# A change to a kernel

A Trainium2 kernel in raw Bass. Each change is traced through the code before it is run; then its result is given, and at the end why.

## The inputs

From the reference program:

~~~python
kernel_name = 'mk_sandwich_d1_jaxref_r8_1482c4'
_drawn_inputs = setup_inputs
def setup_inputs(seed: int=0):
    np.random.seed(seed)
    _w = jnp.asarray
    def _L0_attn_setup():
        import jax, jax.numpy as jnp
        import numpy as np
        B, N, E = (2, 256, 256)
        H, D = (16, 128)
        BASE = 10000.0
        def rope(t, offset=0):
            d = t.shape[-1]
            pos = jnp.arange(t.shape[1], dtype=jnp.float32) + offset
            inv = BASE ** (-jnp.arange(0, d, 2, dtype=jnp.float32) / d)
            ang = pos[:, None] * inv[None, :]
            cos = jnp.cos(ang)[None, :, None, :]
            sin = jnp.sin(ang)[None, :, None, :]
            t1, t2 = (t[..., :d // 2], t[..., d // 2:])
            return jnp.concatenate([t1 * cos - t2 * sin, t2 * cos + t1 * sin], axis=-1)
        key = jax.random.key(seed)
        ks = jax.random.split(key, 6)
        s = lambda k, shape, fan: jax.random.normal(k, shape, jnp.float32) / np.sqrt(fan)
        return {'x': jax.random.normal(ks[0], (B, N, E), jnp.float32), 'Wq': s(ks[1], (H * D, E), E), 'Wkv': s(ks[2], (2 * D, E), E), 'Wkvh': s(ks[3], (2 * H, E), E), 'Wg': s(ks[4], (2 * H, E), E), 'Wout': s(ks[5], (E, H * D), H * D)}
    _L0_attn_in = _L0_attn_setup()
    def _L0_ffn_setup():
        import jax, jax.numpy as jnp
        import numpy as np
        GROUP_SIZE = 64
        def ternary_quant(w_fp32, g=GROUP_SIZE):
            w = w_fp32.astype(jnp.bfloat16)
            w_g = w.reshape(-1, g)
            scale = jnp.clip(jnp.mean(jnp.abs(w_g), axis=-1, keepdims=True), 1e-08, None)
            q = jnp.clip(jnp.round(w_g / scale), -1, 1)
            w_hat = (q * scale).reshape(w.shape)
            return w + jax.lax.stop_gradient(w_hat - w)
        def rms_norm(x):
            eps = jnp.finfo(x.dtype).eps.astype(jnp.float32)
            xf = x.astype(jnp.float32)
            inv = jax.lax.rsqrt(jnp.mean(xf * xf, axis=-1, keepdims=True) + eps)
            return (xf * inv).astype(x.dtype)
        key = jax.random.key(seed)
        k1, k2, k3 = jax.random.split(key, 3)
        B, S, D = (2, 256, 256)
        H = 4 * D
        x = jax.random.normal(k1, (B, S, D), dtype=jnp.float32).astype(jnp.bfloat16)
        w_gate_up = jax.random.normal(k2, (2 * H, D), dtype=jnp.float32) * 0.02
        w_proj = jax.random.normal(k3, (D, H), dtype=jnp.float32) * 0.02
        return {'x': x, 'w_gate_up': w_gate_up, 'w_proj': w_proj}
    _L0_ffn_in = _L0_ffn_setup()
    _d = {'L0_attn_x': _L0_attn_in['x'], 'L0_attn_Wq': _L0_attn_in['Wq'], 'L0_attn_Wkv': _L0_attn_in['Wkv'], 'L0_attn_Wkvh': _L0_attn_in['Wkvh'], 'L0_attn_Wg': _L0_attn_in['Wg'], 'L0_attn_Wout': _L0_attn_in['Wout'], 'L0_ffn_w_gate_up': _L0_ffn_in['w_gate_up'], 'L0_ffn_w_proj': _L0_ffn_in['w_proj']}
    _x0 = _d['L0_attn_x']
    _d['L0_attn_x'] = jax.random.normal(jax.random.fold_in(jax.random.key(seed), 1), (16, 256, 256), dtype=_x0.dtype)
    del _x0
    return _d
def setup_inputs(seed=0):
    import zlib
    import numpy as np
    out = dict(_drawn_inputs(seed))
    spreads = {}
    factors = {}
    for name, (base, spread) in spreads.items():
        noise = np.random.default_rng([zlib.crc32(name.encode()), seed]).standard_normal(out[name].shape)
        drawn = base * np.exp(spread * noise) if base else spread * noise
        out[name] = jnp.asarray(drawn.astype(out[name].dtype))
    for name, factor in factors.items():
        out[name] = (out[name] * factor).astype(out[name].dtype)
    return out
~~~

## The kernel

This version passes the check below. Parts that the changes do not touch are left out, as marked.

~~~python
from contextlib import ExitStack
import numpy as np
import concourse.bass as bass
from concourse import mybir
F32 = mybir.dt.float32
F32R = mybir.dt.float32r
BF16 = mybir.dt.bfloat16
ACT = mybir.ActivationFunctionType
ALU = mybir.AluOpType
AX = mybir.AxisListType
P = 128
BATCH, N, E = 16, 256, 256
H, D = 16, 128
FF = 4 * E
GROUP = 64
LN_EPS = 1e-5
RMS_EPS = float(np.finfo(np.float32).eps)
ROPE_BASE = 10000.0
NT = N // P
ET = E // P
TILES = BATCH * NT
HP = 2
PAIRS = H // HP
STEPS = BATCH * PAIRS
FT = FF // P
MASKED = -1e30
ARENA = 15360
LAG = dict(project=0, cos=0, swap=0, key=0, rope=1, score=1, softmax=2, turn=3, value=4, out=5)
# ... lines 29 to 35 stand in the diff
             store=6, values=6, values_hi=7, values_lo=7, vh_late=7)
TAIL = dict(copy=5, stats=7, invert=9, norm_a=11, norm_b=12, add=14)
TAIL_LAST = dict(copy=5, stats=6, invert=6, norm_a=7, norm_b=7, add=7)
FLAG = dict(stats=0, norm=1, turn=1, up=2, sum=3, down=3, z=3, out=4)
FDRAIN = FLAG["out"]
FLEAD = 8
UNIT0 = dict(stats=1, invert=2, norm=3, turn=4, split=4, split_lo=5, up=PAIRS + 1, multiply=PAIRS + 2)
FSTART = PAIRS + 1
FC = 2
WSTEP = dict(cast=5, sum=6, scale=7, above=9, below=10, decide=14, sign=16, change=17, finish=18, turn=23, copy=23,
             store_chunk=23, next_load=13)
CHUNKS = 6
ROUND = 2 * PAIRS
ROWS_STEP = 1
# ... lines 50 to 52 left out
def sandwich_kernel(nc, x, wq, wkv, wkvh, wg, wout, wgu, wproj, rope, out):
    ctx = ExitStack()
    with ctx:
        def sb(name, shape, dt=F32):
            return ctx.enter_context(nc.sbuf_tensor(name, shape, dt))
        def sem(name):
            return ctx.enter_context(nc.semaphore(name))
        X = sb("X", [P, TILES, E])
        wq_hi = sb("wq_hi", [P, ET, H, D], F32R)
        wq_lo = sb("wq_lo", [P, ET, H, D], F32R)
        wkv_hi = sb("wkv_hi", [P, ET, 2 * D], F32R)
        wkv_lo = sb("wkv_lo", [P, ET, 2 * D], F32R)
        whg_hi = sb("whg_hi", [P, ET, P], F32R)
        whg_lo = sb("whg_lo", [P, ET, P], F32R)
        wo_hi = sb("wo_hi", [P, H, E], F32R)
        wo_lo = sb("wo_lo", [P, H, E], F32R)
        tables = sb("tables", [P, 4, N])
        ident = sb("ident", [P, P])
# ... lines 71 to 76 left out
        xt_hi = [sb(f"xt_hi{i}", [P, ET, N], F32R) for i in range(2)]
        xt_lo = [sb(f"xt_lo{i}", [P, ET, N], F32R) for i in range(2)]
        vals_hi = [sb(f"vals_hi{i}", [P, NT, D], F32R) for i in range(2)]
        vals_lo = [sb(f"vals_lo{i}", [P, NT, D], F32R) for i in range(2)]
        vh_col = [sb(f"vh_col{i}", [P, NT, 2 * H]) for i in range(2)]
# ... lines 82 to 90 left out
        def carve(*shape):
            n = int(np.prod(shape))
            a = arena[:, used[0]:used[0] + n]
            used[0] += n
            assert used[0] <= ARENA
            if len(shape) == 2:
                a = a.rearrange("p (a b) -> p a b", b=shape[1])
            return a
        rope_at = used[0]
        q_rot = [carve(HP, N) for _ in range(2)]
        q_cos = [carve(HP, N) for _ in range(2)]
        q_swap = [carve(HP, N) for _ in range(2)]
        kh_all = [carve(HP, N) for _ in range(4)]
        y_at = used[0]
        y_sb = carve(NT, E)
        y_norm = carve(NT, E)
        T_at = used[0]
        T = [carve(HP, 3 * P) for _ in range(2)]
        k_head = [carve(HP, N) for _ in range(2)]
        front_at_word = used[0]
# ... lines 111 to 117 stand in the diff
        small = carve(128)
        w_stage_at = used[0]
        w_stage = carve(FF)
        w_words = [carve(FF // 2) for _ in range(4)]
        w_bf, w_signs, w_other, w_tern = (a.bitcast(BF16) for a in w_words)
        keys_at = used[0]
        keys = [carve(N) for _ in range(2)][::-1]
        carve(N)
        w_small = carve(64)
        small3 = carve(64)
        used[0] = y_at
        stage_kv = carve(2, E)
        stage_hg = carve(E)
        QF = 4
        stage_q0 = spare[:, 0:QF * E].rearrange("p (h e) -> p h e", e=E)
        used[0] = w_stage_at
        stage_q1 = carve(H - QF, E)
        assert used[0] <= keys_at
        stage_o = X[:, TILES // 2:, :].rearrange("p t e -> p (t e)").rearrange("p (t c) -> p t c", t=ET)
# ... lines 137 to 140 left out
        w_final = [carve(FF // 2) for _ in range(CHUNKS)]
# ... lines 142 to 145 left out
        hid = [carve(FT, N) for _ in range(2)]
        x2n = [carve(NT, E) for _ in range(2)]
        assert used[0] <= y_at
        used[0] = T_at
        sig = [carve(FC * N) for _ in range(2)]
        zn = [carve(NT, E) for _ in range(2)]
        assert used[0] <= front_at_word
        used[0] = front_at_word
        squares = [carve(FT, N)]
        used[0] = w_stage_at
        squares.append(carve(FT, N))
        res = [spare[:, i * NT * E:(i + 1) * NT * E].rearrange("p (t e) -> p t e", e=E) for i in range(2)]
        x2_hi, x2_lo = xt_hi, xt_lo
# ... lines 159 to 183 left out
        kh_dram = nc.dram_tensor("kh_rows", [BATCH, H, N], F32, kind="Internal").ap()
        psum = ctx.enter_context(nc.psum_tensor("psum", [P, 8, 512], F32))
        bank = [psum[:, i, :] for i in range(8)]
        Q_BANK, O_BANK, Y_BANK, F_BANK = bank[0], bank[5], bank[6], bank[7]
        S_BANK, PT_BANK = bank[1:3], bank[3:5]
        Z_BANK = [bank[4], bank[6]]
        heads = lambda ap, n: ap.rearrange("p (h n) -> p h n", n=n)
        consts = sem("consts")
        zeroed = sem("zeroed")
        tables_in = sem("tables_in")
        x_first, x_second, x_half, x_rest = (sem(f"x_{k}") for k in ("first", "second", "half", "rest"))
        w_in = {k: sem(f"w_in_{k}") for k in ("q0", "q1", "kv", "hg", "o")}
        w_turned, w_hi_done, w_lo_done = sem("w_turned"), sem("w_hi_done"), sem("w_lo_done")
        ln1_stats, ln1_aggr, ln1_eps, ln1_inv, ln1_biased, ln1_done = (
            sem(f"ln1_{k}") for k in ("stats", "aggr", "eps", "inv", "biased", "done"))
        xt_turned, xt_hi_done, xt_lo_done = sem("xt_turned"), sem("xt_hi_done"), sem("xt_lo_done")
        kg_ready, k_swapped, k_cos_done, k_sin_done, k_ready = (
            sem(k) for k in ("kg_ready", "k_swapped", "k_cos_done", "k_sin_done", "k_ready"))
        gate_exp, gate_one, decay_done, coef_done, kvw_done, cum_done = (
# ... lines 203 to 208 stand in the diff
        ln2_done, x1_done = sem("ln2_done"), sem("x1_done")
        ln1_neg, ln2_neg = sem("ln1_neg"), sem("ln2_neg")
        q_ready, q_swapped, q_cosined, q_sined, q_roped = (
            sem(k) for k in ("q_ready", "q_swapped", "q_cosined", "q_sined", "q_roped"))
        kh_in = [sem(f"kh_in{i}") for i in range(4)]
        k_scaled = sem("k_scaled")
        s_ready, s_max, p_exp, p_inv, p_ready = (
            sem(k) for k in ("s_ready", "s_max", "p_exp", "p_inv", "p_ready"))
        pt_ready, pt_hi_done, pt_lo_done, o_ready, o_hi_done, o_lo_done, y_added = (
            sem(k) for k in ("pt_ready", "pt_hi_done", "pt_lo_done", "o_ready", "o_hi_done", "o_lo_done", "y_added"))
        wt_rows, wt_in, wt_stored, wt_back = (sem(f"wt_{k}") for k in ("rows", "in", "stored", "back"))
        wt_cast, wt_summed, wt_scaled, wt_above, wt_compared, wt_decided, wt_signed, wt_changed, wt_done, wt_turned, wt_copied = (
            sem(f"wt_{k}") for k in ("cast", "summed", "scaled", "above", "compared", "decided", "signed", "changed", "done",
                                     "turned", "copied"))
        wgu_placed, wpr_placed = sem("wgu_placed"), sem("wpr_placed")
        x2_stats, x2_aggr, x2_eps, x2_neg, x2_inv, x2_biased, x2_norm, x2_turned, x2_hi_done, x2_lo_done = (
            sem(f"x2_{k}") for k in ("stats", "aggr", "eps", "neg", "inv", "biased", "norm", "turned", "hi_done",
                                     "lo_done"))
        gate_ready, up_ready, gate_silu, h_ready, h_squared, ht_hi_done, ht_lo_done = (
            sem(k) for k in ("gate_ready", "up_ready", "gate_silu", "h_ready", "h_squared", "ht_hi_done", "ht_lo_done"))
        h_added, h_summed, sum_ready, z_floored, z_ready = (
            sem(k) for k in ("h_added", "h_summed", "sum_ready", "z_floored", "z_ready"))
        z_stats, z_aggr, z_eps, z_neg, z_inv, z_biased, z_norm, res_done = (
            sem(k) for k in ("z_stats", "z_aggr", "z_eps", "z_neg", "z_inv", "z_biased", "z_norm", "res_done"))
        tile_done = sem("tile_done")
        stored = [sem(f"stored{i}") for i in range(2)]
        block = ctx.enter_context(nc.Block())
        def at_least(eng, s, value):
            if not (isinstance(value, int) and value <= 0):
                eng.wait_ge(s, value)
# ... lines 239 to 243 left out
        def front_at(g0, s, stage):
            if g0 == 0 and FIRST.get(stage) == s:
                return PAIRS
            if g0 + 2 * PAIRS < STEPS and AHEAD.get(stage) == s:
                return g0 + 2 * PAIRS
            if 0 < g0 and g0 + PAIRS < STEPS and FRONT.get(stage) == s:
                return g0 + PAIRS
# ... lines 251 to 264 left out
        def chunks_done(c0, of=1):
# ... lines 266 to 302 left out
        FIRST_BANK = S_BANK[1]
        last_turn = {b: max(i for i, other in enumerate(turn_banks) if other == b) + 1 for b in turn_banks}
        turns = [("kv", wkv_hi, wkv_lo), ("hg", whg_hi, whg_lo)]
        turns += [(("q", 2 * i), wq_hi, wq_lo) for i in range(H // 2)]
        turns += [(("o", 2 * i), wo_hi, wo_lo) for i in range(H // 2)]
        turns = [(*a, b, max([i + 1 for i in range(n) if turn_banks[i] == b], default=0))
                 for n, (a, b) in enumerate(zip(turns, turn_banks))]
        def turn_target(what, w):
            if what == "kv":
                return w[:, :, :], lambda b: b.rearrange("p (k c) -> p k c", k=ET)
            if what == "hg":
                return w[:, :, 0:4 * H], lambda b: b[:, 0:ET * 4 * H].rearrange("p (k c) -> p k c", k=ET)
            kind, h = what
            if kind == "q":
                return w[:, :, h:h + 2, :], lambda b: b.rearrange("p (k h d) -> p k h d", k=ET, h=2)
# ... lines 318 to 325 left out
        def _(sp):
# ... lines 327 to 330 left out
            sp.dma_start(stage_hg[0:2 * H, :], wkvh).then_inc(w_in["hg"], 16)
            sp.dma_start(stage_hg[2 * H:4 * H, :], wg).then_inc(w_in["hg"], 16)
# ... lines 333 to 336 left out
            sp.dma_start(stage_q1, q_rows[:, QF:H, :]).then_inc(w_in["q1"], 16)
# ... lines 338 to 344 left out
            def store_kh(c0, par):
                row = kh_flat[bass.ds(address(c0 * (H * N // PAIRS)), H * N)]
                sp.wait_ge(cum_done, c0 + PAIRS)
                sp.dma_start(row.rearrange("(h n) -> h n", n=N), kv_cum[par][0:H, :]).then_inc(kh_stored, 16)
            def spread_kh(g0, p):
# ... lines 350 to 352 left out
                row = kh_flat[bass.ds(address(g * (H * N // PAIRS)), HP * N)]
# ... lines 354 to 360 left out
            def batch(g0, par, steps):
                for s in range(steps):
# ... lines 363 to 367 left out
                    c0 = front_at(g0, s, "store")
# ... lines 369 to 371 left out
                    if isinstance(g0, int) and g0 == 0 and s >= ROWS_STEP and s < ROWS_STEP + CHUNKS:
                        c = min(1 + s - ROWS_STEP, CHUNKS - 1)
                        o, i_ = rows_dram[1 + s - ROWS_STEP], pr_rows[c - (CHUNKS - ET)] if c >= CHUNKS - ET else gu_rows[c]
                        if c < CHUNKS - ET:
# ... lines 376 to 410 left out
        def _(pool):
            nc.gpsimd.memset(minus_half[:, :], -0.5).then_inc(zeroed, 1)
            nc.gpsimd.memset(ident[:, :], 0.0).then_inc(zeroed, 1)
# ... lines 414 to 418 left out
            for m in (ident, ident_bf):
# ... lines 420 to 530 left out
            def place_down(g0, s):
                c = place_at(g0, s, PLACE_POOL)
                if c is not None:
                    j = c - (CHUNKS - ET)
# ... lines 535 to 558 left out
            def batch(g0, par, steps):
                for s in range(steps):
# ... lines 561 to 565 left out
                    c0 = front_at(g0, s, "invert")
# ... lines 567 to 571 left out
                    c0 = front_at(g0, s, "key_sin")
                    if c0 is not None:
                        key_sin(c0)
                    c0 = front_at(g0, s, "key_rope")
# ... lines 576 to 594 left out
        def _(pe):
            def three_passes(o, pairs_hi_lo, start=True, stop=True, skip=False):
                passes = [ab for ah, al, bh, bl in pairs_hi_lo for ab in ((ah, bh), (ah, bl), (al, bh))]
                for i, (a, b) in enumerate(passes):
                    last = nc.tensor.matmul(o, a, b, start=start and i == 0, stop=stop and i == len(passes) - 1,
                                            skip_group_check=skip)
                return last
            def turn_weight(i):
# ... lines 603 to 608 left out
                if kind == "kv":
                    blocks = [(b[:, (k * 2 + t) * P:(k * 2 + t + 1) * P], stage_kv[:, t, k * P:(k + 1) * P])
                              for k in range(ET) for t in range(2)]
                elif kind == "hg":
                    blocks = [(b[:, k * 4 * H:(k + 1) * 4 * H], stage_hg[0:4 * H, k * P:(k + 1) * P]) for k in range(ET)]
                elif kind == "q":
                    stage, first = (stage_q0, what[1]) if what[1] < QF else (stage_q1, what[1] - QF)
                    blocks = [(b[:, (k * 2 + j) * P:(k * 2 + j + 1) * P], stage[:, first + j, k * P:(k + 1) * P])
                              for k in range(ET) for j in range(2)]
                else:
                    blocks = [(b[:, (j * ET + t) * P:(j * ET + t + 1) * P],
                               stage_o[:, t, (what[1] + j) * D:(what[1] + j + 1) * D])
                              for j in range(2) for t in range(ET)]
                for o, i_ in blocks:
                    n = i_.shape[0]
                    last = nc.tensor.transpose(o, i_, ident[0:n, 0:n])
                last.then_inc(w_turned, 1)
            def turn_x(c0, par):
                at_least(pe, vh_copied, c0)
                if c0 == 0:
                    for t in range(NT):
                        pe.wait_ge(ln1_done, (t + 1) * (PAIRS // NT))
                        for k in range(ET):
                            last = nc.tensor.transpose(FIRST_BANK[:, k * N + t * P:k * N + (t + 1) * P],
                                                       xn[:, t, k * P:(k + 1) * P], ident[:, :])
                    last.then_inc(xt_turned, PAIRS)
# ... lines 635 to 638 left out
                for k in range(ET):
                    for t in range(NT):
                        last = nc.tensor.transpose(F_BANK[:, k * N + t * P:k * N + (t + 1) * P],
                                                   xn[:, t, k * P:(k + 1) * P], ident[:, :])
                last.then_inc(xt_turned, PAIRS)
            def project_keys(c0, par):
                pe.wait_ge(xt_lo_done, c0 + PAIRS)
                xs = [(xt_hi[par][:, k, :], xt_lo[par][:, k, :]) for k in range(ET)]
                three_passes(F_BANK[:, 0:N], [(wkv_hi[:, k, 0:D], wkv_lo[:, k, 0:D], *xs[k]) for k in range(ET)])
                three_passes(F_BANK[:, N:2 * N], [(whg_hi[:, k, :], whg_lo[:, k, :], *xs[k]) for k in range(ET)])\
                    .then_inc(kg_ready, PAIRS)
            def first_keys():
                halves = ((F_BANK[:, 0:N], wkv_hi, wkv_lo, slice(0, D)), (F_BANK[:, N:2 * N], whg_hi, whg_lo, slice(0, P)))
                pe.wait_ge(w_lo_done, 2)
                pe.wait_ge(xt_hi_done, PAIRS)
                for i, (o, hi, lo, c) in enumerate(halves):
                    for k in range(ET):
                        nc.tensor.matmul(o, hi[:, k, c], xt_hi[0][:, k, :], start=i == 0 and k == 0, stop=False,
                                         skip_group_check=True)
                        nc.tensor.matmul(o, lo[:, k, c], xt_hi[0][:, k, :], start=False, stop=False, skip_group_check=True)
                pe.wait_ge(xt_lo_done, PAIRS)
                for o, hi, _, c in halves:
                    for k in range(ET):
                        last = nc.tensor.matmul(o, hi[:, k, c], xt_lo[0][:, k, :], start=False, stop=k == ET - 1,
                                                skip_group_check=True)
                last.then_inc(kg_ready, PAIRS)
            def project_values(c0, par):
                if c0 > 0:
                    pe.wait_ge(cum_done, c0 + PAIRS)
                b = F_BANK if c0 else FIRST_BANK
                for t in range(NT):
                    last = three_passes(b[:, t * D:(t + 1) * D], [
# ... lines 671 to 676 stand in the diff
                for t in range(NT):
                    last = nc.tensor.transpose(F_BANK[:, t * 2 * H:(t + 1) * 2 * H], kv_cum[par][0:2 * H, t * P:(t + 1) * P],
                                               ident[0:2 * H, 0:2 * H])
                last.then_inc(vh_turned, PAIRS)
            def spread_first():
                pe.wait_ge(cum_done, PAIRS)
                for j in range(HP):
                    last = nc.tensor.matmul(S_BANK[0][:, j * N:(j + 1) * N], ident[0:2 * H, j:j + 1].to_broadcast([2 * H, P]),
                                            kv_cum[0][0:2 * H, :], start=True, stop=True, skip_group_check=True)
                last.then_inc(kh_spread, 1)
            def project(g0, par, s):
                at = pair_at(g0, s, LAG["project"])
                if at:
                    g, p, _ = at
# ... lines 691 to 695 left out
                    for j in range(HP):
                        h = p * HP + j
                        last = three_passes(Q_BANK[:, j * N:(j + 1) * N],
                                            [(wq_hi[:, k, h, :], wq_lo[:, k, h, :], xt_hi[par][:, k, :],
                                              xt_lo[par][:, k, :]) for k in range(ET)])
                    last.then_inc(q_ready, 1)
# ... lines 702 to 717 left out
            def turn(g0, par, s):
                at = pair_at(g0, s, LAG["turn"])
                if at:
# ... lines 721 to 725 left out
                    for j in range(HP):
                        b = PT_BANK[j]
                        at_least(pe, pt_lo_done, head_count(g - 1, j))
                        nc.tensor.transpose(b[:, 0:P], tb[:, j, 2 * P:3 * P], ident[:, :])
                        nc.tensor.transpose(b[:, P:2 * P], tb[:, j, 0:P], ident[:, :])
                        nc.tensor.transpose(b[:, 2 * P:3 * P], tb[:, j, P:2 * P], ident[:, :]).then_inc(pt_ready, 1)
            def value(g0, par, s):
                at = pair_at(g0, s, LAG["value"])
                if at:
                    g, p, back = at
                    vh, vl, ph, pl = vals_hi[par ^ back], vals_lo[par ^ back], pt_hi[p % 2], pt_lo[p % 2]
# ... lines 737 to 742 left out
                    first, second = slice(0, 4 * P), slice(4 * P, 6 * P)
                    three_passes(O_BANK, [(vh[:, 0, :], vl[:, 0, :], ph[:, first], pl[:, first])], stop=False, skip=True)
                    three_passes(heads(O_BANK, N)[:, :, P:N], [(vh[:, 1, :], vl[:, 1, :], ph[:, second], pl[:, second])],
                                 start=False, skip=True).then_inc(o_ready, 1)
            def project_out(g0, par, s):
                at = pair_at(g0, s, LAG["out"])
                if at:
# ... lines 750 to 753 left out
                    if isinstance(g0, int) and g < H // HP:
                        pe.wait_ge(w_lo_done, len(turns))
                    for j in range(HP):
                        h = p * HP + j
                        for t in range(NT):
                            ts = slice(t * P, (t + 1) * P)
                            last = three_passes(Y_BANK[:, t * E:(t + 1) * E],
# ... lines 761 to 763 left out
                    last.then_inc(y_added, 1)
            def weights_turn(g0, s):
                c0 = chunk_at(g0, s, "turn")
                if c0 is not None:
                    b = F_BANK.bitcast(BF16)
                    pe.wait_ge(wt_done, chunks_done(c0))
                    pe.wait_ge(vh_copied, g0 + ROUND)
                    for a in range(FF // P):
                        last = nc.tensor.transpose(b[:, a * P:(a + 1) * P], w_tern[:, a * P:(a + 1) * P], ident_bf[:, :])
                    last.then_inc(wt_turned, ROUND)
            def up(u, i, c):
                if c == 0:
                    pe.wait_ge(x2_lo_done, u + 1)
                if u == 0 and c == 0:
                    pe.wait_ge(q_swapped, STEPS)
                    pe.wait_ge(s_max, STEPS * HP)
                    pe.wait_ge(wgu_placed, CHUNKS - ET - 1)
                if u == 0 and c == 1:
                    pe.wait_ge(pt_lo_done, STEPS * HP)
                    pe.wait_ge(wgu_placed, CHUNKS - ET)
                    pe.wait_ge(wpr_placed, ET)
                for half, gone in enumerate((gate_silu, h_ready)):
                    at_least(pe, gone, u * (FT // FC) + (c - 1))
                    for j in range(FC):
                        col = half * FF + (c * FC + j) * P
                        parts = [(k, part[i]) for k in range(ET) for part in (x2_hi, x2_lo)]
                        for n, (k, part) in enumerate(parts):
                            last = nc.tensor.matmul(bank[c % 2 * 2 + half][:, j * N:(j + 1) * N], wgu_t[:, k, col:col + P],
                                                    part[:, k, :], start=n == 0 and j == 0, stop=n == len(parts) - 1,
                                                    skip_group_check=True)
                    last.then_inc((gate_ready, up_ready)[half], 1)
            def turn_x2(u, i):
# ... lines 796 to 799 left out
                for k in range(ET):
                    for t in range(NT):
                        last = nc.tensor.transpose(F_BANK[:, k * N + t * P:k * N + (t + 1) * P],
                                                   x2_rows(u, i)[:, t, k * P:(k + 1) * P], ident[:, :])
                last.then_inc(x2_turned, 1)
            def sum_tiles(u, i, tiles):
                at_least(pe, z_floored, u)
                for t in range(NT):
                    for f in tiles:
                        last = nc.tensor.matmul(O_BANK[:, t:t + 1], squares[i][:, f, t * P:(t + 1) * P], ones[:, :],
                                                start=t == 0 and f == 0, stop=f == tiles[-1], skip_group_check=True)
                last.then_inc(sum_ready, 1)
            def down(u, i):
                for c in range(FT // FC):
# ... lines 814 to 822 left out
                    for t in range(NT):
                        parts = [(f, part[i]) for f in range(c * FC, (c + 1) * FC) for part in (ht_hi, ht_lo)]
                        for n, (f, part) in enumerate(parts):
                            last = nc.tensor.matmul(Z_BANK[i][:, t * E:(t + 1) * E], part[:, f, t * P:(t + 1) * P],
                                                    wpr_t[:, f, :], start=c == 0 and t == 0 and n == 0, stop=f == FT - 1,
                                                    skip_group_check=True)
                last.then_inc(z_ready, 1)
# ... lines 830 to 840 left out
                    if not last_unit(u):
                        pe.wait_ge(h_summed, u + 1)
                        sum_tiles(u, i, range(FC))
                at = unit_at(u0, s, FLAG["up"])
                if at:
                    up(*at, 2)
                at = unit_at(u0, s, FLAG["turn"])
                if at and at[0] > 0:
                    turn_x2(*at)
                at = unit_at(u0, s, FLAG["up"])
                if at:
                    up(*at, 3)
            def batch(g0, par, steps):
# ... lines 854 to 862 stand in the diff
                        turn_vh(0, 0)
                    c0 = front_at(g0, s, "vh_late")
                    if c0 is not None:
                        turn_vh(c0, 1 - par)
                    c0 = front_at(g0, s, "keys")
                    if c0 is not None:
                        project_keys(c0, 1 - par)
                    weights_turn(g0, s)
                    if is_first(g0, s):
                        turn_weight(3)
                        project_values(0, 0)
                    for i in later_turns(g0, s):
                        turn_weight(i)
                    if is_first(g0, s):
                        spread_first()
                    c0 = front_at(g0, s, "turn")
                    if c0 is not None:
                        turn_x(c0, 1 - par)
# ... lines 881 to 886 stand in the diff
                    if first_unit_at(g0, s, "up"):
                        up(0, 0, 0)
                    early_unit_step(g0, s, step)
            pe.wait_ge(consts, 3)
            turn_weight(0)
            turn_weight(1)
            turn_x(0, 0)
            turn_weight(2)
            first_keys()
            over_batches(pe, batch)
            over_units(pe, step)
        @block.scalar
        def _(act):
            def weight_hi(i):
# ... lines 901 to 903 left out
                nc.scalar.activation(o, view(bank[b]), ACT.Copy).then_inc(w_hi_done, 1)
# ... lines 905 to 917 left out
            def split_x(c0, par):
                act.wait_ge(xt_turned, c0 + PAIRS)
                at_least(act, q_ready, c0 - PAIRS)
                nc.scalar.activation(xt_hi[par][:, :, :].rearrange("p k n -> p (k n)"), F_BANK if c0 else FIRST_BANK, ACT.Copy)\
                    .then_inc(xt_hi_done, PAIRS)
            def swap_keys(c0):
                act.wait_ge(gate_one, c0 + PAIRS)
                at_least(act, k_ready, c0)
                nc.scalar.activation(k_swap[0:D // 2, :], F_BANK[D // 2:D, 0:N], ACT.Copy).then_inc(k_swapped, PAIRS // 2)
                nc.scalar.activation(k_swap[D // 2:D, :], F_BANK[0:D // 2, 0:N], ACT.Copy).then_inc(k_swapped, PAIRS // 2)
            def gates(c0):
                act.wait_ge(kg_ready, c0 + PAIRS)
                nc.scalar.activation(F_BANK[2 * H:4 * H, N:2 * N], F_BANK[2 * H:4 * H, N:2 * N], ACT.Exp, scale=-1.0)\
                    .then_inc(gate_exp, PAIRS)
            def copy_first():
                act.wait_ge(kh_spread, 1)
                nc.scalar.activation(kh_all[0].rearrange("p h n -> p (h n)"), S_BANK[0], ACT.Copy).then_inc(kh_in[0], 16)
            def values_hi(c0, par):
                act.wait_ge(v_ready, c0 + PAIRS)
                at_least(act, o_ready, c0 - PAIRS)
# ... lines 938 to 943 stand in the diff
                nc.scalar.activation(y_sb.rearrange("p t e -> p (t e)"), Y_BANK, ACT.Copy).then_inc(y_copied, PAIRS)
            def swap(g0, s):
                at = pair_at(g0, s, LAG["swap"])
                if at:
                    g, p, _ = at
                    half = D // 2
                    act.wait_ge(q_cosined, g + 1)
                    at_least(act, q_roped, g - 1)
                    flat = q_swap[p % 2].rearrange("p h n -> p (h n)")
                    nc.scalar.activation(flat[0:half, :], Q_BANK[half:D, :], ACT.Copy)
                    nc.scalar.activation(flat[half:D, :], Q_BANK[0:half, :], ACT.Copy).then_inc(q_swapped, 1)
            def exponent(g0, s):
                at = pair_at(g0, s, LAG["softmax"])
                if at:
# ... lines 958 to 967 left out
            def split_pt(g0, par, s):
                at = pair_at(g0, s, LAG["turn"])
                if at:
                    g, p, back = at
                    vh = vh_col[par ^ back]
# ... lines 973 to 975 left out
                    for j in range(HP):
                        h, b = H + p * HP + j, PT_BANK[j]
                        act.wait_ge(pt_ready, head_count(g, j))
                        nc.scalar.activation(pt_hi[p % 2][:, j * N:(j + 1) * N], b[:, 0:N], ACT.Copy, scale=vh[:, 0, h:h + 1])
                        nc.scalar.activation(pt_hi[p % 2][:, HP * N + j * P:HP * N + (j + 1) * P], b[:, N:N + P], ACT.Copy,
                                             scale=vh[:, 1, h:h + 1]).then_inc(pt_hi_done, 1)
            def split_o(g0, s):
                at = pair_at(g0, s, LAG["value"])
                if at:
# ... lines 985 to 987 left out
                    nc.scalar.activation(o_hi[p % 2].rearrange("p h n -> p (h n)"), O_BANK, ACT.Copy).then_inc(o_hi_done, 1)
            def weights_cast(g0, s):
                c0 = chunk_at(g0, s, "cast")
                if c0 is not None:
                    act.wait_ge(wt_in, chunks_done(c0))
                    at_least(act, wt_done, chunks_done(c0) - ROUND)
                    nc.scalar.activation(w_bf, w_stage, ACT.Copy).then_inc(wt_cast, ROUND)
            def weights_copy(g0, s):
                c0 = chunk_at(g0, s, "copy")
                if c0 is not None:
                    act.wait_ge(wt_turned, chunks_done(c0))
                    nc.scalar.activation(w_turned_bf.bitcast(BF16), F_BANK.bitcast(BF16), ACT.Copy).then_inc(wt_copied, ROUND)
# ... lines 1000 to 1006 left out
            def high_hidden(u, i, c):
# ... lines 1008 to 1010 left out
                nc.scalar.activation(ht_hi[i][:, tiles, :], hid[i][:, tiles, :], ACT.Copy).then_inc(ht_hi_done, 1)
# ... lines 1012 to 1030 left out
            def split_x2(u, i):
# ... lines 1032 to 1035 left out
                nc.scalar.activation(x2_hi[i][:, :, :].rearrange("p k n -> p (k n)"), F_BANK, ACT.Copy)\
# ... lines 1037 to 1066 left out
            def batch(g0, par, steps):
                for s in range(steps):
                    exponent(g0, s)
                    first_silu(g0, s)
                    c0 = front_at(g0, s, "gates")
# ... lines 1072 to 1076 left out
                    c0 = front_at(g0, s, "values_hi")
                    if c0 is not None:
                        values_hi(c0, 1 - par)
# ... lines 1080 to 1082 left out
                    if g0 == STEPS:
                        split_o(g0, s)
                    swap(g0, s)
                    c0 = front_at(g0, s, "split")
                    if c0 is not None:
                        split_x(c0, 1 - par)
                    c0 = front_at(g0, s, "key_swap")
                    if c0 is not None:
                        swap_keys(c0)
                    for t, stage in enumerate(("norm_a", "norm_b")):
                        c0 = tail_at(g0, s, stage)
                        if c0 is not None:
                            norm_y(c0, (t,))
# ... lines 1096 to 1101 stand in the diff
                    if first_unit_at(g0, s, "split"):
                        split_x2(0, 0)
                    if first_unit_at(g0, s, "up"):
                        activate(0, 0, 0)
                    early_unit_step(g0, s, step)
                    if is_first(g0, s):
                        weight_hi(3)
                        values_hi(0, 0)
                    for i in later_turns(g0, s):
                        weight_hi(i)
                    if is_first(g0, s):
                        copy_first()
                    weights_copy(g0, s)
# ... lines 1115 to 1124 left out
        def _(dve):
            nc.vector.memset(whg_hi[:, :, 4 * H:P].bitcast(F32), 0.0).then_inc(ln2_done, PAIRS)
            nc.vector.memset(whg_lo[:, :, 4 * H:P].bitcast(F32), 0.0).then_inc(x1_done, PAIRS)
# ... lines 1128 to 1147 left out
            def split_x(c0, par):
                dve.wait_ge(xt_hi_done, c0 + PAIRS)
                nc.vector.tensor_tensor(xt_lo[par][:, :, :].rearrange("p k n -> p (k n)"), F_BANK if c0 else FIRST_BANK,
                                        xt_hi[par][:, :, :].rearrange("p k n -> p (k n)").bitcast(F32), ALU.subtract)\
                    .then_inc(xt_lo_done, PAIRS)
            rows = slice(0, 2 * H)
            def keys_cos(c0):
# ... lines 1155 to 1157 left out
                nc.vector.tensor_tensor(k_cos, F_BANK[:, 0:N], cosk, ALU.mult).then_inc(k_cos_done, PAIRS)
            def gates_one(c0):
                dve.wait_ge(gate_exp, c0 + PAIRS)
                at_least(dve, decay_done, c0)
                nc.vector.tensor_scalar(gate_e[rows, :], F_BANK[2 * H:4 * H, N:2 * N], 1.0, None, ALU.add)\
                    .then_inc(gate_one, PAIRS)
            def decays(c0, half):
# ... lines 1165 to 1168 left out
                nc.vector.reciprocal(F_BANK[2 * H:4 * H, N:2 * N][:, tokens], gate_e[rows, tokens])\
                    .then_inc(decay_done, PAIRS // 2)
            def coefs(c0):
                dve.wait_ge(decay_done, c0 + PAIRS)
                nc.vector.tensor_tensor_scan(coef[rows, :], ones[2 * H:4 * H, :].to_broadcast([2 * H, N]),
                                             F_BANK[2 * H:4 * H, N:2 * N], 1.0, ALU.mult, ALU.mult)\
                    .then_inc(coef_done, PAIRS)
            def weigh_kv(c0):
                dve.wait_ge(coef_done, c0 + PAIRS)
                nc.vector.tensor_tensor(F_BANK[rows, N + 1:2 * N], F_BANK[rows, N + 1:2 * N], coef[rows, 0:N - 1], ALU.mult)\
                    .then_inc(kvw_done, PAIRS)
            def sum_kv(c0, par):
                dve.wait_ge(kvw_done, c0 + PAIRS)
                at_least(dve, kh_stored, c0 * (16 // PAIRS) - 16)
                nc.vector.tensor_tensor_scan(kv_cum[par][rows, :], ones[rows, :].to_broadcast([2 * H, N]), F_BANK[rows, N:2 * N],
                                             0.0, ALU.mult, ALU.add)\
                    .then_inc(cum_done, PAIRS)
            def values_lo(c0, par):
                dve.wait_ge(v_hi_done, c0 + PAIRS)
                nc.vector.tensor_tensor(vals_lo[par][:, :, :].rearrange("p t d -> p (t d)"), (F_BANK if c0 else FIRST_BANK)[:, 0:N],
                                        vals_hi[par][:, :, :].rearrange("p t d -> p (t d)").bitcast(F32), ALU.subtract)\
# ... lines 1190 to 1197 stand in the diff
                for t in range(NT):
                    nc.vector.bn_stats(ln2_stat[:, t, :], y_sb[:, t, :]).then_inc(ln2_stats, PAIRS // NT)
            def gather_y(c0):
                dve.wait_ge(ln2_stats, c0 + PAIRS)
                for t in range(NT):
                    nc.vector.bn_aggr(ln2_agg[:, t, :], ln2_stat[:, t, :]).then_inc(ln2_aggr, PAIRS // NT)
            def queries_cos(g0, s):
                at = pair_at(g0, s, LAG["cos"])
                if at:
                    g, p, _ = at
                    dve.wait_ge(q_ready, g + 1)
                    at_least(dve, q_roped, g - 1)
                    nc.vector.tensor_tensor(q_cos[p % 2], heads(Q_BANK, N), cosq.unsqueeze(1).to_broadcast([P, HP, N]),
                                            ALU.mult).then_inc(q_cosined, 1)
# ... lines 1212 to 1232 left out
            def split_pt(g0, par, s, j):
                at = pair_at(g0, s, LAG["turn"])
                if at:
                    g, p, back = at
                    vh, h, b = vh_col[par ^ back], H + p * HP + j, PT_BANK[j]
                    dve.wait_ge(pt_hi_done, head_count(g, j))
                    at_least(dve, o_ready, g - 1)
                    for t, (o, i) in enumerate(((slice(j * N, (j + 1) * N), slice(0, N)),
                                                (slice(HP * N + j * P, HP * N + (j + 1) * P), slice(N, N + P)))):
                        last = nc.vector.scalar_tensor_tensor(pt_lo[p % 2][:, o], b[:, i], vh[:, t, h:h + 1],
                                                              pt_hi[p % 2][:, o].bitcast(F32), ALU.mult, ALU.subtract)
                    last.then_inc(pt_lo_done, 1)
# ... lines 1245 to 1252 left out
            def weights_sum(g0, s):
                c0 = chunk_at(g0, s, "sum")
# ... lines 1255 to 1294 left out
            def place_up(g0, s):
                c = place_at(g0, s, PLACE_DVE)
                if c is not None:
                    dve.wait_ge(wt_back, 16 * CHUNKS)
                    dve.wait_ge(q_ready, STEPS - PAIRS + 2 * c + 2)
                    nc.vector.tensor_copy(wgu_t[:, :, c * 512:(c + 1) * 512].rearrange("p k (t c) -> p t k c", c=P),
                                          w_final[c].bitcast(BF16).rearrange("p (t k c) -> p t k c", k=ET, c=P))\
# ... lines 1302 to 1349 left out
            def split_x2(u, i):
                dve.wait_ge(x2_hi_done, u + 1)
                nc.vector.tensor_tensor(x2_lo[i][:, :, :].rearrange("p k n -> p (k n)"), F_BANK,
                                        x2_hi[i][:, :, :].rearrange("p k n -> p (k n)").bitcast(F32), ALU.subtract)\
                    .then_inc(x2_lo_done, 1)
            def step(u0, s):
# ... lines 1356 to 1362 left out
                at = unit_at(u0, s, FLAG["sum"])
# ... lines 1364 to 1385 left out
            def batch(g0, par, steps):
                if isinstance(g0, int) and g0 == 0:
                    dve.wait_ge(x_second, 16)
                for s in range(steps):
# ... lines 1390 to 1394 left out
                    c0 = front_at(g0, s, "split_lo")
                    if c0 is not None:
                        split_x(c0, 1 - par)
                    c0 = front_at(g0, s, "key_cos")
                    if c0 is not None:
                        keys_cos(c0)
                    for half, stage in enumerate(("decay_a", "decay_b")):
                        c0 = front_at(g0, s, stage)
                        if c0 is not None:
                            decays(c0, half)
                    c0 = front_at(g0, s, "coef")
                    if c0 is not None:
                        coefs(c0)
                    c0 = tail_at(g0, s, "stats")
                    if c0 is not None:
# ... lines 1410 to 1418 stand in the diff
                    for t, stage in enumerate(("stats_a", "stats_b")):
                        c0 = front_at(g0, s, stage)
                        if c0 is not None:
                            stats_x(c0, (t,))
                            if t == NT - 1:
                                gather_x(c0)
                    c0 = front_at(g0, s, "weigh")
                    if c0 is not None:
                        weigh_kv(c0)
                    c0 = front_at(g0, s, "sum")
                    if c0 is not None:
                        sum_kv(c0, 1 - par)
# ... lines 1431 to 1436 stand in the diff
                        stats_x2(0)
                    if first_unit_at(g0, s, "split_lo"):
                        split_x2(0, 0)
                    if g0 < STEPS:
                        split_o(g0, s)
                    if not is_first(g0, s):
                        queries_cos(g0, s)
                    for j in range(HP):
                        split_pt(g0, par, s, j)
                    if g0 == STEPS:
                        split_o(g0, s)
                    for j in range(HP):
                        maxima(g0, s, j)
                    if is_first(g0, s - VH_STEP):
                        copy_vh(0, 0)
                    c0 = front_at(g0, s, "vh_late")
                    if c0 is not None:
                        copy_vh(c0, 1 - par)
                    if is_first(g0, s):
                        values_lo(0, 0)
# ... lines 1457 to 1486 left out
def rope_tables():
    d = np.arange(0, D, 2, dtype=np.float32)
    inv = (ROPE_BASE ** (-d.astype(np.float64) / D)).astype(np.float32)
# ... lines 1490 to 1492 left out
    return np.stack([c, s, c / np.sqrt(D), s / np.sqrt(D)], axis=1).astype(np.float32)
# ... lines 1494 to 1505 left out
~~~

## The check

Each version is built for the chip and then run in the instruction-level simulator with its race detector on. The run must end, and the outputs must be finite and agree with the reference within bounds. A version can fail by a data race, a semaphore race, a deadlock, NaN or inf, wrong values, a read of memory that it has not written, or a refusal by the build. The simulator fills memory that was never written with NaN and refuses most reads of bytes that still belong to an earlier tile.

## Change 1, to the kernel above

~~~diff
--- before.py
+++ after.py
@@ -29,7 +29,7 @@
 DRAIN = LAG["out"] + 3
 VH_STEP = 1
 FRONT = dict(turn=0, split=0, split_lo=1, keys=1, gates=2, gates_one=2, key_swap=2, key_cos=3, key_sin=3, key_rope=4,
-             decay_a=3, decay_b=4, coef=5, weigh=5, sum=5, store=6, values=5, values_hi=6, values_lo=6, vh=7)
+             decay_a=3, decay_b=4, coef=5, weigh=5, sum=5, store=6, made=5, taken=5, turned=6, values_hi=7, values_lo=7, vh=7)
 AHEAD = dict(stats_a=3, stats_b=4, invert=5, norm_a=6, norm_b=7)
 FIRST = dict(stats_a=0, stats_b=0, invert=0, norm_a=1, norm_b=1, turn=2, split=2, split_lo=3, keys=3, gates=4,
              gates_one=4, key_swap=4, key_cos=5, key_sin=5, key_rope=6, decay_a=5, decay_b=6, coef=6, weigh=6, sum=6,
@@ -111,7 +111,7 @@
         xn = carve(NT, E)
         k_cos, k_swap = carve(N), carve(N)
         gate_e = carve(N)
-        carve(N)
+        v_flat = carve(N)
         coef = carve(N)
         carve(N)
         kv_cum = [carve(N) for _ in range(2)]
@@ -203,6 +203,7 @@
             sem(k) for k in ("gate_exp", "gate_one", "decay_done", "coef_done", "kvw_done", "cum_done"))
         v_ready, v_hi_done, v_lo_done, vh_turned, vh_copied = (
             sem(k) for k in ("v_ready", "v_hi_done", "v_lo_done", "vh_turned", "vh_copied"))
+        v_made, v_taken = sem("v_made"), sem("v_taken")
         kh_stored, kh_spread = sem("kh_stored"), sem("kh_spread")
         y_copied, ln2_stats, ln2_aggr, ln2_eps, ln2_inv, ln2_biased = (
             sem(k) for k in ("y_copied", "ln2_stats", "ln2_aggr", "ln2_eps", "ln2_inv", "ln2_biased"))
@@ -671,6 +672,19 @@
                         (xt_hi[par][:, k, t * P:(t + 1) * P], xt_lo[par][:, k, t * P:(t + 1) * P],
                          wkv_hi[:, k, D:2 * D], wkv_lo[:, k, D:2 * D]) for k in range(ET)])
                 last.then_inc(v_ready, PAIRS)
+            def make_values(c0, par):
+                pe.wait_ge(cum_done, c0 + PAIRS)
+                three_passes(F_BANK[:, 0:N], [(wkv_hi[:, k, D:2 * D], wkv_lo[:, k, D:2 * D], xt_hi[par][:, k, :],
+                                               xt_lo[par][:, k, :]) for k in range(ET)]).then_inc(v_made, PAIRS)
+            def turn_values(c0, par):
+                pe.wait_ge(v_taken, c0 - PAIRS)
+                for t in range(NT):
+                    last = nc.tensor.transpose(F_BANK[:, N + t * 2 * H:N + (t + 1) * 2 * H],
+                                               kv_cum[par][0:2 * H, t * P:(t + 1) * P], ident[0:2 * H, 0:2 * H])
+                last.then_inc(vh_turned, PAIRS)
+                for t in range(NT):
+                    last = nc.tensor.transpose(F_BANK[:, t * D:(t + 1) * D], v_flat[:, t * P:(t + 1) * P], ident[:, :])
+                last.then_inc(v_ready, PAIRS)
             def turn_vh(c0, par):
                 pe.wait_ge(cum_done, c0 + PAIRS)
                 pe.wait_ge(v_lo_done, c0 + PAIRS)
@@ -854,9 +868,6 @@
                 for s in range(steps):
                     turn(g0, par, s)
                     value(g0, par, s)
-                    c0 = front_at(g0, s, "vh")
-                    if c0 is not None:
-                        turn_vh(c0, 1 - par)
                     project(g0, par, s)
                     score(g0, par, s)
                     if is_first(g0, s - VH_STEP):
@@ -881,6 +892,12 @@
                     c0 = front_at(g0, s, "values")
                     if c0 is not None:
                         project_values(c0, 1 - par)
+                    c0 = front_at(g0, s, "made")
+                    if c0 is not None:
+                        make_values(c0, 1 - par)
+                    c0 = front_at(g0, s, "turned")
+                    if c0 is not None:
+                        turn_values(c0, 1 - par)
                     if first_unit_at(g0, s, "turn"):
                         turn_x2(0, 0)
                     project_out(g0, par, s)
@@ -938,6 +955,10 @@
                 nc.scalar.activation(vals_hi[par][:, :, :].rearrange("p t d -> p (t d)"),
                                      (F_BANK if c0 else FIRST_BANK)[:, 0:N], ACT.Copy)\
                     .then_inc(v_hi_done, PAIRS)
+            def take_values(c0):
+                act.wait_ge(v_made, c0 - PAIRS)
+                at_least(act, v_ready, c0)
+                nc.scalar.activation(v_flat, F_BANK[:, 0:N], ACT.Copy).then_inc(v_taken, PAIRS)
             def copy_y(c0):
                 act.wait_ge(y_added, c0 + PAIRS)
                 act.wait_ge(ln2_done, c0 + PAIRS)
@@ -1096,6 +1117,9 @@
                         c0 = front_at(g0, s, stage)
                         if c0 is not None:
                             norm_x(c0, (t,))
+                    c0 = front_at(g0, s, "taken")
+                    if c0 is not None:
+                        take_values(c0)
                     weights_cast(g0, s)
                     if first_unit_at(g0, s, "norm"):
                         norm_x2(0, 0)
@@ -1190,8 +1214,10 @@
                     .then_inc(v_lo_done, PAIRS)
             def copy_vh(c0, par):
                 dve.wait_ge(vh_turned, c0 + PAIRS)
+                dve.wait_ge(v_hi_done, c0 + PAIRS)
                 at_least(dve, pt_hi_done, (c0 - PAIRS) * HP)
-                nc.vector.tensor_copy(vh_col[par][:, :, :].rearrange("p t h -> p (t h)"), F_BANK[:, 0:NT * 2 * H])\
+                first = N if c0 > PAIRS else 0
+                nc.vector.tensor_copy(vh_col[par][:, :, :].rearrange("p t h -> p (t h)"), F_BANK[:, first:first + NT * 2 * H])\
                     .then_inc(vh_copied, PAIRS)
             def stats_y(c0):
                 dve.wait_ge(y_copied, c0 + PAIRS)
@@ -1410,9 +1436,6 @@
                         stats_y(c0)
                         gather_y(c0)
                     invert_sums(g0, s)
-                    c0 = front_at(g0, s, "vh")
-                    if c0 is not None:
-                        copy_vh(c0, 1 - par)
                     c0 = front_at(g0, s, "gates_one")
                     if c0 is not None:
                         gates_one(c0)
@@ -1431,6 +1454,9 @@
                     c0 = front_at(g0, s, "values_lo")
                     if c0 is not None:
                         values_lo(c0, 1 - par)
+                    c0 = front_at(g0, s, "vh")
+                    if c0 is not None:
+                        copy_vh(c0, 1 - par)
                     weights_above(g0, s)
                     weights_change(g0, s)
                     if first_unit_at(g0, s, "stats"):
~~~

### Trace

1. Hunks in order.
 - `FRONT`: drops `values=5`; adds `made=5, taken=5, turned=6`; moves `values_hi`, `values_lo` from 6 to 7; `vh` stays 7.
 - Arena: the unnamed `carve(N)` after `gate_e` becomes `v_flat`, same size.
 - Semaphores `v_made`, `v_taken` added.
 - PE: `make_values` (F_BANK[:, 0:N]), `turn_values` (F_BANK[:, N:N+64], then 0:N; increments `vh_turned`, `v_ready`).
 - PE batch: the `vh` call of `turn_vh` is removed; calls for `made` and `turned` are added beside `values`.
 - ACT: `take_values` copies F_BANK[:, 0:N] to `v_flat`; it is called at `taken`.
 - DVE: `copy_vh` gains a wait on `v_hi_done` and a column offset `first`; its `vh` call moves behind `values_lo`.

2. Which batches take which path? `front_at` gives c0 = PAIRS = 8 only through `FIRST`, and g0 + 8 through `FRONT` when 0 < g0 and g0 + 8 < 128. `FIRST` prints `values=6, values_hi=7, values_lo=7, vh_late=7`. Batch 0 calls `project_values(0, 0)` and `turn_vh(0, 0)` directly. So c0 = 0 and 8 use the old path, and c0 = 16, 24, ..., 120 use the new one. `front_at(..., "values")` now hits only through `FIRST`, since `FRONT.get` returns None.

3. Do the counts fit a path that starts at c0 = 16? For c0 = 16, `make_values` raises `v_made` to 8 and `take_values` waits for c0 - PAIRS = 8. `v_taken` becomes 8 and `turn_values` waits for 8. At c0 = 64 (g0 = 56) six earlier trips gave 48, this one makes 56, and the wait is 56. At c0 = 120 it is 14 trips, 112, and the wait is 112. Exact at each trip. `v_ready` is 8 after batch 0, 16 after c0 = 8 and 24 after c0 = 16, so `values_hi`'s wait for c0 + PAIRS stays right. `vh_turned` and `vh_copied` rise by 8 for each batch, once each: `turn_vh` for 0 and 8, `turn_values` afterwards.

4. Is the product right? `make_values` takes stationary `wkv_hi[:, k, D:2 * D]` [128, 128] and moving `xt_hi[par][:, k, :]` [128, 256]. By the Trainium skill's TensorE page a matmul is lhsT.T @ rhs, so the output is [d, token], 256 fp32 columns, half a bank. The three passes are hi·hi, hi·lo, lo·hi, the same terms as before with the operands exchanged. `turn_values` transposes `v_flat[:, t*P:(t+1)*P]` into columns t*D, giving [token, d], the layout that `values_hi` and `values_lo` read from `[:, 0:N]`. The source, the output and `ident` are all fp32. No operand is illegal: ACT reads PSUM and writes SBUF, and PE writes only PSUM.

5. Could `make_values` overwrite live F_BANK data? It waits for `cum_done` c0 + PAIRS, the same guard as `project_values` for c0 > 0, at the same step 5. `sum_kv` is the last printed reader of the gate half. Key readers `keys_cos` and `swap_keys` come earlier; `keys_cos` is ahead of `sum_kv` on DVE. The wait inside `keys_cos` is left out, but this boundary has the same guard and the same overwritten bytes.

6. Can `take_values` be overtaken by PE? PE rewrites F_BANK only in `turn_values`, which begins with `pe.wait_ge(v_taken, c0 - PAIRS)`. Between make and turned (steps 5 and 6) no other printed F_BANK write exists: `turn_x` is at 0, `project_keys` at 1, and `weights_turn` waits on `vh_copied`. ACT reads alone, as DVE's next F_BANK access is `values_lo`.

7. `v_flat` reuse: the write for c0 waits `at_least(act, v_ready, c0)`. For c0 = 24 that is 24, reached by the last transpose of c0 = 16. The read of `v_flat` for c0 follows `v_taken`, so ACT has written it. Does another view share the word range? `squares[0]` is 2048 words from `front_at_word`: xn 0-511, k_cos/k_swap 512-1023, gate_e 1024-1279, v_flat 1280-1535. It does overlap, but `squares` belongs to the unit phase; `up(0, ...)` waits `q_swapped` for STEPS, and `v_flat` is last read at g0 = 112, step 6. PE runs that read before later work. The placement of `w_final` is in left-out lines; its 6 * 512 = 3072 words equal `w_stage` (1024) plus four 512-word areas, but its start is not printed. No verdict rests on it.

8. Bank conflict after the two sets of transposes: `vh_turned` is raised while PE still writes columns 0:N of the same bank. If `copy_vh` ran on `vh_turned` alone, it would collide with PE; the PSUM page says two engines in one bank and quadrant collide even at different columns. The added `dve.wait_ge(v_hi_done, c0 + PAIRS)` closes this: `v_hi_done` needs `v_ready`, raised by the last transpose, and also means ACT has finished reading. DVE's own `values_lo` waits for the same. ACT and DVE do not overlap there.

9. Does the next PE write wait for `values_lo`? `turn_x` and `weights_turn` wait for `vh_copied`, not for `v_lo_done`. Formerly `vh_copied` followed `v_lo_done` through `turn_vh`. Now `copy_vh` stands after `values_lo` on the DVE queue. The VectorE page says the next operation does not start until the pipe empties, and the PSUM page calls the VectorE queue strict FIFO. That page warns about a same-engine read after write, but both instructions here only read the bank, and `copy_vh` reads nothing that `values_lo` writes. Thus the `vh_copied` increment falls after `values_lo`'s read.

10. Column choice: `first = N if c0 > PAIRS else 0`. `turn_vh` writes 0:64 for c0 = 0 and 8, and `first` is 0 for both. `turn_values` writes N:N+64 for c0 >= 16, and `first` is 256. Could c0 be symbolic? `project_values` already evaluates `c0 > 0`, and `front_at` evaluates `0 < g0`. A loop value of g0 is above 0 there, so c0 > 8 holds. N + 64 = 320 is within 512.

11. `has_written`: the transposes into N:N+64 and 0:N accumulate onto nothing. The product group ended with `stop` before ACT read it. Clearing the bits does not clear data, by the PSUM page, so `vh` columns survive the later transposes.

12. Deadlock at step 5-6? PE step 5: make_values, then project_out. ACT step 5 reaches `take_values` after `swap`, which needs `q_cosined` of step 5, whose `q_ready` comes earlier on PE. PE step 6 then needs `v_taken`. No ACT item of step 5 waits on PE step 6.

13. Deadlock at step 7? PE `weights_turn` at step 7 (23 = 16 + 7) waits `vh_copied` g0 + 16, exactly this batch's copy. DVE must reach `copy_vh`: ahead of it are `stats_y` (y_copied from step 5), `invert_sums` and `values_lo`. ACT's `values_hi` precedes `weights_copy`, and needs `v_ready` from PE step 6 and `o_ready` g0, reached at step 3. PE's turn, value, project and score precede `weights_turn`, so ACT work on them is fed. No printed DVE or ACT item before these waits needs PE `project_out` of step 7. The order closes.

14. Late consumers: `vals` for c0 are first read by `value` at step 4 of the next batch, and `vh_col` by `split_pt` at step 3. Both are ready at step 7. The overwritten `vals_hi[1 - par]` is guarded by `o_ready`, and `vh_col` by `pt_hi_done` for ACT and by the chain of waits behind `v_hi_done` for DVE. `kv_cum[par]` read by `turn_values` is rewritten two batches later, after PE has raised later `kg_ready` values. `xt[par]` is protected by `q_ready`, behind make_values on PE.

15. For c0 = 0 and 8 the added `v_hi_done` wait is already implied, since `turn_vh` waits `v_lo_done`. It adds no cycle.

16. Weighing: no fault was found in counts, layout, bank sharing or slot reuse. The riskiest access is the DVE read of F_BANK at N after an early `vh_turned`, closed by `dve.wait_ge(v_hi_done, c0 + PAIRS)`. Next is F_BANK's release by `vh_copied`, closed by queue order after `values_lo`. The remaining doubt lies in left-out alias lines for `v_flat` and hidden waits. The forecast is a pass.

Verdict before the run: it passes the check (chance of passing: 87 in 100).

### Result

The version passed the check. It also gave the right result on a Trainium2 chip.

## Why change 1 passed

A near version failed with a data race:

~~~text
PsumBankConflict: PSUM bank conflict (core 0): Activation READ(psum) and the earlier PE WRITE(psum) both use PSUM bank 7, partitions 0-31, and nothing orders them: the earlier instruction is PE instruction #640 and engine Activation is only synchronized with PE instructions through #638.
Prior Instruction I-3623 :  PE Matmult out=[dt.float32@psum_set+3872:[[4096, 128], [1, 32]]] in=[dt.float32@ident_set:[[128, 32], [1, 32]], dt.float32@arena_set+10880:[[15360, 32], [1, 128]]] start_tensor_calc=True stop_tensor_calc=True is_transpose=True tile_size=(32, 128) tile_position=(0, 0)  update:S[vh_turned]+=8
[cut]
~~~

From that version to this one:

~~~diff
--- before.py
+++ after.py
@@ -680,10 +680,10 @@
                 pe.wait_ge(v_taken, c0 - PAIRS)
                 for t in range(NT):
-                    last = nc.tensor.transpose(F_BANK[:, t * D:(t + 1) * D], v_flat[:, t * P:(t + 1) * P], ident[:, :])
-                last.then_inc(v_ready, PAIRS)
-                for t in range(NT):
                     last = nc.tensor.transpose(F_BANK[:, N + t * 2 * H:N + (t + 1) * 2 * H],
                                                kv_cum[par][0:2 * H, t * P:(t + 1) * P], ident[0:2 * H, 0:2 * H])
                 last.then_inc(vh_turned, PAIRS)
+                for t in range(NT):
+                    last = nc.tensor.transpose(F_BANK[:, t * D:(t + 1) * D], v_flat[:, t * P:(t + 1) * P], ident[:, :])
+                last.then_inc(v_ready, PAIRS)
             def turn_vh(c0, par):
                 pe.wait_ge(cum_done, c0 + PAIRS)
@@ -1437,7 +1437,4 @@
                         gather_y(c0)
                     invert_sums(g0, s)
-                    c0 = front_at(g0, s, "vh")
-                    if c0 is not None:
-                        copy_vh(c0, 1 - par)
                     c0 = front_at(g0, s, "gates_one")
                     if c0 is not None:
@@ -1458,4 +1455,7 @@
                     if c0 is not None:
                         values_lo(c0, 1 - par)
+                    c0 = front_at(g0, s, "vh")
+                    if c0 is not None:
+                        copy_vh(c0, 1 - par)
                     weights_above(g0, s)
                     weights_change(g0, s)
~~~

The risk is bank 7, shared by two sets of transposes while ACT and DVE wait to read it. `turn_values` issues the `kv_cum` transposes first (`vh_turned`), then the `v_flat` transposes, whose last one raises `v_ready`. `values_hi` waits for `v_ready`, so every PE write of the set is ordered before the ACT read.

The near version raised `v_ready` after the `v_flat` transposes and then still wrote the `vh` columns. The message fits: ACT is synchronized through #638, and the PE write is #640, updating `vh_turned`. Its offset 3872 is 7·512 + 288, column N + 32, the second `kv_cum` transpose. The ACT instruction is not named; likely it is `values_hi`.

The rule comes from the message (bank and partitions, not columns), and the Trainium skill's PSUM page says the same: two engines in one bank and quadrant collide even on disjoint columns.

For DVE, `dve.wait_ge(v_hi_done, c0 + PAIRS)` keeps `copy_vh` off PE's writes. The move of `copy_vh` behind `values_lo` matters too: in the near order `vh_copied` came before `values_lo` had read F_BANK, so `weights_turn` could likely overwrite it.

The trace in hindsight. The forecast was right. Step 8 decided it, but only in part: it notes that `v_ready` is "raised by the last transpose", yet uses this for the DVE read alone. The ACT read by `values_hi`, the pair in the message, is never tested, and step 16 ranks the DVE read riskiest. Step 9 is false in "the next operation does not start until the pipe empties": the VectorE page adds that an operation that is not held starts earlier. The in-order queue still carries the conclusion. The counts of steps 3, 7 and 13 recount correctly. Steps 5 and 7 leaned on left-out lines (the wait in `keys_cos`, the start of `w_final`); the passing run settles both for the simulator, and the chip result was right.

To carry over. When one PE routine writes a PSUM bank for two readers with two semaphores, check for each reader that it waits, directly or through another engine's increment, for the last PE write to that bank, and that the bank's release follows the last read.
